# Causal attention with relative bias, then a top-two mixture of experts

A Trainium2 kernel in raw Bass, and a series of changes to it. Each change is traced through the code, then its result is given.

The kernel normalises 2048 tokens, runs causal attention for 16 heads in four groups of four, and then sends every token to two of sixteen experts through 48 slot tiles. Each engine has its own program, and counting semaphores, many of them offset by `PRIME`, order the programs. In attention the tensor engine walks 40 steps of 128 keys against up to 512 queries: score pairs rotate over three `pair_ps` buffers, the scalar engine writes their exponentials to two `prob` buffers, and `pe_pv` accumulates into `out_ps`. `misc_ps` serves, one use at a time, the windows that give the next group's softmax shift, the transpose of that shift and the transposes of the outputs; sums above `SAFE_SUM` cause a second pass with exact maxima. In the expert loop gpsimd gathers weights six tiles ahead into eight `expert_w` buffers, the tensor engine does the up and down products, the vector engine takes each output tile's statistics and finishes the tile, and `y_stats_ready` and `slot_y_ready` report those two stages back.

## The inputs

The reference program's inputs, by name, type and shape:

~~~text
L0_attn_x: float32 [1, 2048, 128]
L0_attn_Wq: float32 [128, 128]
L0_attn_bq: float32 [128]
L0_attn_Wk: float32 [128, 128]
L0_attn_bk: float32 [128]
L0_attn_Wv: float32 [128, 128]
L0_attn_bv: float32 [128]
L0_attn_Wo: float32 [128, 128]
L0_attn_bo: float32 [128]
L0_attn_rel_emb: float32 [32, 16]
L0_ffn_router_w: float32 [16, 128]
L0_ffn_router_b: float32 [16]
L0_ffn_w1: float32 [16, 256, 128]
L0_ffn_w2: float32 [16, 128, 256]
L0_ffn_w3: float32 [16, 256, 128]
L0_ffn_ln_g: float32 [16, 128]
L0_ffn_ln_b: float32 [16, 128]
~~~

## The kernel

This version passes the check below. Parts that the changes do not touch are left out, as marked.

~~~python
from contextlib import ExitStack
import numpy as np
import concourse.bass as bass
from concourse import mybir
F32 = mybir.dt.float32
BF16 = mybir.dt.bfloat16
I32 = mybir.dt.int32
U32 = mybir.dt.uint32
ALU = mybir.AluOpType
ACT = mybir.ActivationFunctionType
AX = mybir.AxisListType
P = 128
N = 2048
D = 128
H = 16
HD = D // H
T = N // P
QC = 4
CH = QC * P
C = T // QC
GH = 4
G = H // GH
PARTS = 3
PROD = PARTS * PARTS * HD
ROWS = PROD + PARTS
BUCKETS = 32
MAX_DISTANCE = 128
SCALE = HD ** -0.5
SPAN = 3 * P
MASKED = -3.0e38
EPS = 1e-5
VW = 16
COLS = P // GH
SAFE_SUM = 1.0e30
E = 16
FF = 256
TOP = 2
SLOT_TILES = N * TOP // P + E - 1
LOOP_TILES = 48
NB = 4
WB = 8
AHEAD = WB - 2
MADE_TILES = LOOP_TILES + AHEAD
WROW = 2 * FF + FF + 2 * D
def interleaved(c):
    far = [j for j in range(QC * (c + 1)) if j < QC * c - 1]
    near = [j for j in range(QC * (c + 1)) if j >= QC * c - 1]
    order = []
    while far or near:
        order += far[:1] + near[:1]
        far, near = far[1:], near[1:]
    return order
STEPS = [(c, j) for c in range(C) for j in interleaved(c)]
FIRST_STEP = [min(u for u, (c, _) in enumerate(STEPS) if c == k) for k in range(C)]
LAST_STEP = [max(u for u, (c, _) in enumerate(STEPS) if c == k) for k in range(C)]
NS = len(STEPS)
PAIRS = GH // 2
BIASED = [(c, j) for c, j in STEPS if j >= QC * c - 1]
PRIME = 4
ST_BUFS = 3
P_BUFS = 2
# ... lines 62 to 75 left out
    def __init__(self, engine, sem):
        self.engine, self.sem, self.base, self.done = engine, sem, 0, 0
    def did(self, instruction):
        instruction.then_inc(self.sem, 1)
        self.done += 1
    def wait(self):
        self.engine.wait_ge(self.sem, self.base + self.done)
    def round(self, index, size):
        self.start, self.size, self.base, self.done = self.base + self.done, size, self.base + self.done + index * size, 0
    def rounds_end(self, count):
        assert self.done == self.size, (self.done, self.size)
        self.base, self.done = self.start + count * self.size, 0
def build(nc, x, w_t, bqk, rows, rel, router_t, experts, hot, mask, ident, tri, iota, partition, ones, out):
    ctx = ExitStack()
    def sb(name, shape, dt=F32):
        return ctx.enter_context(nc.sbuf_tensor(name, shape, dt))
    def sem(name):
        return ctx.enter_context(nc.semaphore(name))
    parts_dram = nc.dram_tensor("parts_dram", [2, H, PARTS, HD, N], BF16).ap()
    shift_dram = nc.dram_tensor("shift_dram", [2, PARTS, GH * T, P], BF16).ap()
    bias_dram = nc.dram_tensor("bias_dram", [H, SPAN], F32).ap()
    slots_in = nc.dram_tensor("slots_in", [MADE_TILES * P, D], F32).ap()
    slots_out = nc.dram_tensor("slots_out", [LOOP_TILES * P, D], F32).ap()
    with ctx:
# ... lines 100 to 103 left out
        router_sb = sb("router_sb", [D, E])
        ident_sb = sb("ident_sb", [P, P])
        tri_sb = sb("tri_sb", [P, 2, P], BF16)
        iota_sb = sb("iota_sb", [P, 64])
        part_sb = sb("part_sb", [P, 1])
        one_row = sb("one_row", [1, P])
        zeros = sb("zeros", [P, 2 * D])
        xn = sb("xn", [P, T, D])
        attended = xn
        xnT = sb("xnT", [D, N])
        xnT_keys = sb("xnT_keys", [D, N])
        st6 = sb("st6", [P, T, 6])
        mv = sb("mv", [P, T, 2])
# ... lines 117 to 187 left out
        ps = ctx.enter_context(nc.psum_tensor("ps", [P, 8, CH], F32))
# ... lines 189 to 220 left out
        zeros_set = sem("zeros_set")
        slots_zeroed = sem("slots_zeroed")
        slots_filled = sem("slots_filled")
        v_ones_set = sem("v_ones_set")
        PRE_PROJ = 3 * C
        CONSTS = 7
        WEIGHTS = 4
        def attention_sems(tag):
            names = ("aug_in v_ready shift_ready shift_out shift_in scores_ready biased probs_ready "
                     "pv_done out_copied misc_ready misc_free out_done").split()
            return {n: sem(f"{tag}_{n}") for n in names}
        att = attention_sems("att")
        exact = attention_sems("exact")
# ... lines 234 to 259 left out
        tanh_ready = sem("tanh_ready")
        result_ready = sem("result_ready")
        result_out = sem("result_out")
        MISC_G = T + 1 + C
        light = [u for u, (c, j) in enumerate(STEPS) if j < QC * c]
        out_turn = {min(u for u in light if u >= LAST_STEP[c] + 3): c for c in range(C - 1)}
        rest = [u for u in light if u not in out_turn and u >= FIRST_STEP[2]]
        window_at = {u: t for t, u in enumerate(rest[:T])}
        shift_at = rest[T]
        def apart(engine):
            engine.sem_inc(passed, 1)
        def pe_window(s, b, tile, uses):
            nc.tensor.wait_ge(s["misc_free"], PRIME + uses)
            for h in range(GH):
                cols = slice(tile * P, (tile + 1) * P)
                last = nc.tensor.matmul(misc_ps[:, h * P:(h + 1) * P], aug[b][0:PROD, 0, h, cols],
                                        aug[b][0:PROD, 1, h, cols], start=True, stop=True)
            last.then_inc(s["misc_ready"], 1)
        def pe_shift(s, uses):
            nc.tensor.wait_ge(s["misc_free"], PRIME + uses)
            nc.tensor.wait_ge(s["shift_ready"], 1 + 2 * s["groups_shifted"])
            apart(nc.tensor)
            nc.tensor.transpose(misc_ps[0:GH * T, 0:P], neg_max[:, :], ident_sb[:, :]).then_inc(s["misc_ready"], 1)
        def pe_out_turn(s, q, c, uses):
            nc.tensor.wait_ge(s["out_copied"], PRIME + q + 1)
            nc.tensor.wait_ge(s["misc_free"], PRIME + uses)
            for t in range(QC):
                last = nc.tensor.transpose(misc_ps[:, t * P:(t + 1) * P], o_sb[c % 2][:, t * P:(t + 1) * P],
                                           ident_sb[:, :])
            last.then_inc(s["misc_ready"], 1)
        def pe_pv(s, g, b, u):
            c, j = STEPS[u]
            first = max(j, QC * c)
            col = (first - QC * c) * P
            n = CH - col
            if u in FIRST_STEP:
                nc.tensor.wait_ge(s["out_copied"], PRIME + g * C + c)
            nc.tensor.wait_ge(s["probs_ready"], PRIME + g * (PAIRS * NS) + PAIRS * (u + 1))
            for h in range(GH):
                last = nc.tensor.matmul(out_ps[h * COLS:h * COLS + VW, col:CH], v_aug[b][:, j, h, :],
                                        prob[u % P_BUFS][:, h, 0:n], start=(u in FIRST_STEP), stop=(u in LAST_STEP),
                                        skip_group_check=True)
            last.then_inc(s["pv_done"], 1)
        def pe_group(s, g, b, prepare):
            misc = s["misc_first"] + g * s["misc_group"]
            used = 0
            s["groups_shifted"] = g + 1
            nc.tensor.wait_ge(s["aug_in"], 16 * AUG_DMAS * (g + 1))
            nc.tensor.wait_ge(s["shift_in"], 16 * (g + 1))
            nc.tensor.wait_ge(s["v_ready"], g + 1)
            for u, (c, j) in enumerate(STEPS):
                first = max(j, QC * c)
                n = (QC * (c + 1) - first) * P
                for pair in range(PAIRS):
                    k = PAIRS * u + pair
                    freed = k - ST_BUFS + 1 if k >= ST_BUFS else [-1, 0, -2][k]
                    nc.tensor.wait_ge(s["probs_ready"], PRIME + g * (PAIRS * NS) + freed)
                    for i in range(2):
                        h = 2 * pair + i
                        nc.tensor.matmul(pair_ps[k % ST_BUFS][:, i, 0:n], aug[b][:, 1, h, j * P:(j + 1) * P],
                                         aug[b][:, 0, h, first * P:first * P + n],
                                         start=True, stop=True).then_inc(s["scores_ready"], 1)
                if u:
                    pe_pv(s, g, b, u - 1)
                if prepare and u in window_at:
                    tile = window_at[u]
                    if tile == 0:
                        nc.tensor.wait_ge(s["aug_in"], 16 * AUG_DMAS * (g + 2))
                    pe_window(s, 1 - b, tile, misc + used)
                    used += 1
                if prepare and u == shift_at:
                    pe_shift(s, misc + used)
                    used += 1
                if u in out_turn:
                    pe_out_turn(s, g * C + out_turn[u], out_turn[u], misc + used)
                    used += 1
            pe_pv(s, g, b, NS - 1)
            pe_out_turn(s, g * C + C - 1, C - 1, misc + used)
        def act_group(s, g, b):
            for u, (c, j) in enumerate(STEPS):
                n = (QC * (c + 1) - max(j, QC * c)) * P
                for pair in range(PAIRS):
                    k = PAIRS * u + pair
                    if (c, j) in BIASED:
                        nc.scalar.wait_ge(s["biased"], g * (GH * len(BIASED)) + GH * BIASED.index((c, j)) + 2 * (pair + 1))
                    else:
                        nc.scalar.wait_ge(s["scores_ready"], PRIME + g * (GH * NS) + 2 * (k + 1))
                    if pair == 0:
                        nc.scalar.wait_ge(s["pv_done"], PRIME + g * NS + u - P_BUFS + 1)
                    nc.scalar.activation(prob[u % P_BUFS][:, 2 * pair:2 * pair + 2, 0:n],
                                         pair_ps[k % ST_BUFS][:, :, 0:n], ACT.Exp).then_inc(s["probs_ready"], 1)
        def dve_window(s, steps, head, tile, uses):
            nc.vector.wait_ge(s["misc_ready"], uses + 1)
            steps.did(nc.vector.tensor_tensor(scored[:, :].rearrange("p (h k) -> p h k", h=GH),
                                              misc_ps[:, :].rearrange("p (h k) -> p h k", h=GH),
                                              bias_pm[:, bass.ds(head, GH), 0:P], ALU.add))
            steps.wait()
            nc.vector.reduce_max(row_max[:, :, tile:tile + 1], scored[:, :].rearrange("p (h k) -> p h k", h=GH),
                                 AX.X).then_inc(s["misc_free"], 1)
        def dve_shift(s, steps, uses):
            nc.vector.wait_ge(s["misc_free"], PRIME + uses)
            nc.vector.tensor_scalar(neg_max[:, :], row_max[:, :, :].rearrange("p h t -> p (h t)"), -1.0, None,
                                    ALU.mult).then_inc(s["shift_ready"], 1)
            nc.vector.wait_ge(s["misc_ready"], uses + 1)
            steps.did(nc.vector.tensor_copy(shift_f[:, :], misc_ps[0:GH * T, 0:P]))
            steps.wait()
            for a in range(PARTS):
                if a == PARTS - 1:
                    nc.vector.tensor_copy(shift_p[:, a, :], shift_f[:, :]).then_inc(s["shift_ready"], 1)
                    break
                steps.did(nc.vector.tensor_copy(shift_p[:, a, :], shift_f[:, :]))
                steps.wait()
                steps.did(nc.vector.tensor_tensor(shift_f[:, :], shift_f[:, :], shift_p[:, a, :], ALU.subtract))
                steps.wait()
            nc.vector.sem_inc(s["misc_free"], 1)
        def dve_out_copy(s, g, c):
            nc.vector.wait_ge(s["pv_done"], PRIME + g * NS + LAST_STEP[c] + 1)
            nc.vector.tensor_copy(o_sb[c % 2][:, :], out_ps[:, :]).then_inc(s["out_copied"], 1)
        def dve_out_norm(s, steps, head, c, uses):
            nc.vector.wait_ge(s["misc_ready"], uses + 1)
            view = misc_ps[:, :].rearrange("p (t h v) -> p t h v", t=QC, h=GH)
            tiles = slice(QC * c, QC * c + QC)
            nc.vector.tensor_copy(l_all[:, tiles, bass.ds(head, GH)], view[:, :, :, HD])
            steps.did(nc.vector.reciprocal(l_rcp[:, :, :], view[:, :, :, HD]))
            steps.wait()
            to = o_all[:, tiles, bass.ds(head * HD, GH * HD)].rearrange("p t (h d) -> p t h d", h=GH)
            for t in range(QC):
                last = nc.vector.tensor_tensor(to[:, t], view[:, t, :, 0:HD],
                                               l_rcp[:, t, :].unsqueeze(2).to_broadcast([P, GH, HD]), ALU.mult)
            last.then_inc(s["misc_free"], 1)
# ... lines 390 to 417 left out
        DVE_WINDOW = 1
        DVE_SHIFT = 1 + 2 * (PARTS - 1)
        DVE_GROUP = T * DVE_WINDOW + DVE_SHIFT + C
        def pool_v(s, b, head):
            nc.gpsimd.tensor_copy(v_aug[b][:, :, :, 0:HD],
                                  v_all[:, :, bass.ds(head * HD, GH * HD)].rearrange("p t (h d) -> p t h d", h=GH)
                                  ).then_inc(s["v_ready"], 1)
        def sync_aug(s, b, head):
            first = head * HD * N
            for kp in range(PARTS):
                row = kp * PARTS * HD
                q_rows = bass.AP(parts_dram.tensor, PARTS * first, [[N, PARTS * HD], [PARTS * HD * N, GH], [1, N]])
                nc.sync.dma_start(aug[b][row:row + PARTS * HD, 0, :, :], q_rows).then_inc(s["aug_in"], 16)
                for qp in range(PARTS):
                    k_rows = bass.AP(parts_dram.tensor, PARTS * (P * N + first) + kp * HD * N,
                                     [[N, HD], [PARTS * HD * N, GH], [1, N]])
                    nc.sync.dma_start(aug[b][row + qp * HD:row + (qp + 1) * HD, 1, :, :], k_rows
                                      ).then_inc(s["aug_in"], 16)
        def sync_shift(s, b, done):
            nc.sync.wait_ge(s["shift_ready"], 2 * (done + 1))
            nc.sync.dma_start(shift_dram[b].rearrange("a g n -> g a n"), shift_p[:, :, :]).then_inc(s["shift_out"], 16)
            nc.sync.wait_ge(s["shift_out"], 16 * (done + 1))
            nc.sync.dma_start(aug[b][PROD:ROWS, 0, :, :].rearrange("p h n -> p (h n)"),
                              shift_dram[b].rearrange("a g n -> a (g n)")).then_inc(s["shift_in"], 16)
        AUG_DMAS = PARTS * (1 + PARTS)
        def next_head(n, half):
            return (2 * n + 1) * GH if half == 0 else 2 * GH
        MAX_UNITS = [(t, k) for t in range(T) for k in range(t // QC + 1)]
        def pe_maxima(s, g, b):
            nc.tensor.wait_ge(s["aug_in"], 16 * AUG_DMAS * (g + 1))
            nc.tensor.wait_ge(s["probs_ready"], PRIME + g * (PAIRS * NS))
            for v, (t, k) in enumerate(MAX_UNITS):
                n = (min(QC * (k + 1), t + 1) - QC * k) * P
                nc.tensor.wait_ge(exact_max_free, PRIME + g * len(MAX_UNITS) + v)
                for h in range(GH):
                    last = nc.tensor.matmul(ps[:, h, 0:n], aug[b][0:PROD, 0, h, t * P:(t + 1) * P],
                                            aug[b][0:PROD, 1, h, k * CH:k * CH + n], start=True, stop=True)
                last.then_inc(exact_max_ready, 1)
        def dve_maxima(steps, g, head):
            for v, (t, k) in enumerate(MAX_UNITS):
# ... lines 458 to 467 left out
                if k == t // QC:
                    nc.vector.wait_ge(exact_max_free, PRIME + g * len(MAX_UNITS) + v + 1)
                    steps.did(nc.vector.reduce_max(row_max[:, :, t:t + 1], part_max[:, :, 0:k + 1], AX.X))
            steps.wait()
        DVE_MAXIMA = sum(tile >= t - 1 for t, k in MAX_UNITS for tile in range(QC * k, min(QC * (k + 1), t + 1))) + T
        att["misc_first"], att["misc_group"] = T + 1, MISC_G
        exact["misc_first"], exact["misc_group"] = 1, C + 1
        def redo_needed(engine):
            engine.wait_ge(redo_known, 1)
            return engine.value_load(redo[0:1, 0:1], min_val=0, max_val=1)
        def padding(b, side):
            return aug[b][P // 2:P, side, :, :].rearrange("p h n -> p (h n)").bitcast(F32)
        block = ctx.enter_context(nc.Block())
        @block.sync
        def _(sync):
            sync.dma_start(ident_sb[:, :], ident).then_inc(consts_in, 16)
            for c in range(C):
                tokens = x[c * CH:(c + 1) * CH, :].rearrange("(t p) d -> p t d", p=P)
                sync.dma_start(x_sb[:, QC * c:QC * (c + 1), :], tokens).then_inc(x_in[c], 16)
            sync.dma_start(w_sb[:, :, :], w_t).then_inc(weights_in, 16)
            sync.dma_start(bqk_sb[:, :], bqk).then_inc(weights_in, 16)
            sync.dma_start(row_sb[:, :], rows).then_inc(weights_in, 16)
            sync.dma_start(router_sb[:, :], router_t).then_inc(weights_in, 16)
            sync.wait_ge(zeros_set, 1)
            for s in range(0, MADE_TILES, 2):
                sync.dma_start(slots_in[s * P:(s + 2) * P, :].rearrange("(t p) d -> p t d", p=P),
                               zeros[:, :].rearrange("p (t d) -> p t d", t=2)).then_inc(slots_zeroed, 16)
            sync.wait_ge(bias_rows_ready, 1)
            sync.dma_start(bias_dram, bias_rows).then_inc(bias_rows_out, 16)
            sync.wait_ge(bias_rows_out, 16)
            sync.dma_start(bias_pm[:, :, :], bass.AP(bias_dram.tensor, 0, [[1, P], [SPAN, H], [1, 2 * P]])
                           ).then_inc(bias_in, 16)
            for side in range(2):
                for a in range(PARTS):
                    sync.wait_ge(parts_ready, side * PARTS + a + 1)
                    rows_a = bass.AP(parts_dram.tensor, (side * P * PARTS + a * HD) * N,
                                     [[PARTS * HD * N, H], [N, HD], [1, N]])
                    sync.dma_start(rows_a, qk_part[:, side, a, :]).then_inc(parts_out, 16)
            sync.wait_ge(padding_set, 3)
            for b in range(2):
                sync.dma_start(aug[b][PROD:ROWS, 1, :, :].rearrange("p h n -> p (h n)"), ones).then_inc(aug_ones_in, 16)
            sync.wait_ge(parts_out, 16 * 2 * PARTS)
            sync_aug(att, 0, 0)
            sync_shift(att, 0, 0)
            sync.wait_ge(padding_set, 4)
            with sync.Fori(0, G // 2) as n:
                for half in range(2):
                    g = 2 * n + half
                    sync.wait_ge(att["scores_ready"], PRIME + g * (GH * NS))
                    sync_aug(att, 1 - half, next_head(n, half))
                    sync_shift(att, 1 - half, g + 1)
# ... lines 519 to 547 left out
        def _(pool):
            steps = Steps(nc.gpsimd, pool_done)
            nc.gpsimd.memset(zeros[:, :], 0.0).then_inc(zeros_set, 1)
            nc.gpsimd.memset(one_row[:, :], 1.0).then_inc(one_row_set, 1)
            steps.did(nc.gpsimd.memset(neg_half[:, :], -0.5))
# ... lines 553 to 557 left out
            for b, side in ((0, 0), (0, 1), (1, 1)):
                nc.gpsimd.memset(padding(b, side), 0.0).then_inc(padding_set, 1)
            pool.wait_ge(padding_set, 3)
            nc.gpsimd.memset(v_aug[0][:, :, :, :], 1.0).then_inc(v_ones_set, 1)
            pool.wait_ge(proj_ready, PRE_PROJ)
            nc.gpsimd.memset(v_aug[1][:, :, :, :], 1.0).then_inc(v_ones_set, 1)
            pool.wait_ge(v_ones_set, 2)
            pool_v(att, 0, 0)
            pool.wait_ge(slots_zeroed, 16 * (MADE_TILES // 2))
            pool.wait_ge(slots_ready, 1)
            pool.wait_ge(att["v_ready"], 1)
            nc.gpsimd.memset(padding(1, 0), 0.0).then_inc(padding_set, 1)
            pool.wait_ge(padding_set, 4)
            for t in range(T):
                for k in range(TOP):
                    pool.indirect_dma_start(
                        out=slots_in[:, :], out_offset=bass.IndirectOffsetOnAxis(ap=slot_i[:, k, t:t + 1], axis=0),
                        in_=xn[:, t, :], in_offset=None).then_inc(slots_filled, 16)
            with pool.Fori(0, G // 2) as n:
                for half in range(2):
                    g = 2 * n + half
                    pool.wait_ge(att["pv_done"], PRIME + g * NS)
                    apart(pool)
                    pool_v(att, 1 - half, next_head(n, half))
            pool.wait_ge(att["v_ready"], G + 1)
            with pool.If(redo_needed(pool)):
                with pool.Fori(0, G) as g:
                    pool.wait_ge(exact["pv_done"], PRIME + g * NS)
                    apart(pool)
                    pool_v(exact, 0, g * GH)
                pool.wait_ge(exact["pv_done"], PRIME + G * NS)
            pool.wait_ge(attended_ready, C)
            pool.wait_ge(att["shift_in"], 16 * (G + 1))
            def fetch(s, b):
                nc.gpsimd.tensor_copy(wrow_now[:, b:b + 1], wrow_i[:, bass.ds(s, 1)]).then_inc(idx_ready, 1)
                pool.wait_ge(idx_ready, s + 1)
                apart(pool)
                pool.indirect_dma_start(
                    out=expert_w[b], out_offset=None, in_=experts[:, :],
                    in_offset=bass.IndirectOffsetOnAxis(ap=wrow_now[:, b:b + 1], axis=0)).then_inc(expert_in[b], 16)
            for s in range(AHEAD):
                fetch(s, s)
            with pool.Fori(0, LOOP_TILES // WB) as n:
                for i in range(WB):
                    s = n * WB + i
                    pool.wait_ge(slot_y_ready, PRIME + s - 1)
                    apart(pool)
                    fetch(s + AHEAD, (i + AHEAD) % WB)
                    pool.wait_ge(y_stats_ready, s + 1)
                    apart(pool)
                    nc.gpsimd.tensor_scalar(y_eps[:, :], y_mv[:, i % 2, 1:2], EPS, None, ALU.add).then_inc(y_rstd_ready, 1)
                    pool.wait_ge(y_rstd_ready, 2 * s + 1)
                    apart(pool)
                    nc.gpsimd.tensor_tensor(y_rstd[:, i % 2:i % 2 + 1], y_eps[:, :], neg_half[:, 0:1],
                                            ALU.pow).then_inc(y_rstd_ready, 1)
            for b in range(NB):
                pool.wait_ge(slot_y_out[b], 16 * (LOOP_TILES // NB + 1))
            pool.wait_ge(hidden_ready, PRIME + LOOP_TILES + 1)
            pool.wait_ge(slot_xT_ready, LOOP_TILES + 2)
            for b in range(WB):
                pool.wait_ge(expert_in[b], 16 * len(range(b, LOOP_TILES + AHEAD, WB)))
            for b in range(NB):
                pool.wait_ge(slot_x_in[b], 16 * len(range(b, LOOP_TILES + NB, NB)))
            for t in range(T):
                for k in range(TOP):
                    pool.indirect_dma_start(
                        out=chosen[k][:, t, :], out_offset=None, in_=slots_out[:, :],
                        in_offset=bass.IndirectOffsetOnAxis(ap=slot_i[:, k, t:t + 1], axis=0)
                        ).then_inc(chosen_in[t // QC], 16)
        @block.tensor
        def _(pe):
            pe.wait_ge(consts_in, 16 * CONSTS)
            for t in range(T):
                pe.wait_ge(xn_ready, t + 1)
                nc.tensor.transpose(ps[:, t // QC, (t % QC) * P:(t % QC + 1) * P], xn[:, t, :], ident_sb[:, :]
                                    ).then_inc(xT_in_psum, 1)
            nc.tensor.matmul(ps[0:H, 7, 0:SPAN], rel_sb[:, :], hot_sb, start=True, stop=True).then_inc(bias_in_psum, 1)
            pe.wait_ge(weights_in, 16 * WEIGHTS)
            pe.wait_ge(one_row_set, 1)
            for t in range(T):
                pe.wait_ge(xT_ready, t // QC + 1)
                nc.tensor.matmul(ps[:, 6, t * E:(t + 1) * E], xnT[:, t * P:(t + 1) * P], router_sb[:, :],
                                 start=True, stop=False)
                last = nc.tensor.matmul(ps[:, 6, t * E:(t + 1) * E], one_row[:, :], row_sb[:, 2 * D:2 * D + E],
                                        start=False, stop=True)
            last.then_inc(logits_in_psum, 1)
            for i in range(2 * C):
                c = i % C
                if i >= 2:
                    pe.wait_ge(proj_ready, i - 1)
                nc.tensor.matmul(ps[:, 4 + i % 2, :], w_sb[:, i // C, :], xnT[:, c * CH:(c + 1) * CH],
                                 start=True, stop=True).then_inc(proj_in_psum, 1)
            for c in range(C):
                i = 2 * C + c
                pe.wait_ge(proj_ready, i - 1)
                pe.wait_ge(xT_keys_ready, c + 1)
                for t in range(QC):
                    to = ps[:, 4 + i % 2, t * P:(t + 1) * P]
                    tok = (QC * c + t) * P
                    nc.tensor.matmul(to, xnT_keys[:, tok:tok + P], w_sb[:, 2, :], start=True, stop=False)
                    last = nc.tensor.matmul(to, one_row[:, :], row_sb[:, 0:D], start=False, stop=True)
                last.then_inc(proj_in_psum, 1)
            pe.wait_ge(routed_ready, 1)
            for k in range(2):
                last = nc.tensor.matmul(ps[:, 7, k * T * E:(k + 1) * T * E], tri_sb[:, k, :],
                                        is_routed[:, :, :].rearrange("p t e -> p (t e)"), start=True, stop=True)
            last.then_inc(counts_in_psum, 1)
            pe.wait_ge(slots_ready, 1)
            pe.wait_ge(proj_ready, PRE_PROJ)
            pe.wait_ge(aug_ones_in, 32)
            pe.wait_ge(att["aug_in"], 16 * AUG_DMAS)
            for t in range(T):
                pe_window(att, 0, t, t)
            att["groups_shifted"] = 0
            pe_shift(att, T)
            with pe.Fori(0, G // 2) as n:
                for half in range(2):
                    pe_group(att, 2 * n + half, half, True)
            pe.wait_ge(largest_sum_ready, 1)
            nc.tensor.transpose(misc_ps[0:1, 0:P], largest_sum[:, :], ident_sb[:, :]).then_inc(largest_sum_turned, 1)
            with pe.If(redo_needed(pe)):
                with pe.Fori(0, G) as g:
# ... lines 680 to 682 left out
                    pe_group(exact, g, 0, False)
                pe.wait_ge(exact["misc_free"], PRIME + G * exact["misc_group"])
            for t in range(T):
                last = nc.tensor.transpose(ps[:, t // QC, (t % QC) * P:(t % QC + 1) * P], o_all[:, t, :], ident_sb[:, :])
                if t % QC == QC - 1:
                    last.then_inc(o_transposed, 1)
            for c in range(C):
                pe.wait_ge(oT_ready, c + 1)
                for t in range(QC):
                    to = ps[:, 4 + c % 2, t * P:(t + 1) * P]
                    tok = (QC * c + t) * P
                    if c >= 2 and t == 0:
                        pe.wait_ge(attended_ready, c - 1)
                    nc.tensor.matmul(to, oT[:, tok:tok + P], w_sb[:, 3, :], start=True, stop=False)
                    last = nc.tensor.matmul(to, one_row[:, :], row_sb[:, D:2 * D], start=False, stop=True)
                last.then_inc(y_in_psum, 1)
            def turn(s, i):
                pe.wait_ge(slot_x_in[i % NB], 16 * (round_of(s, i) + 1))
                nc.tensor.transpose(ps[:, 2 + i % 2, 0:P], slot_x[i % NB], ident_sb[:, :]).then_inc(slot_xT_in_psum, 1)
            def up(s, i):
                pe.wait_ge(slot_xT_ready, s + 1)
                pe.wait_ge(expert_in[i % WB], 16 * (round_of(s, i, WB) + 1))
                for f in range(2 * FF // P):
                    last = nc.tensor.matmul(ps[:, i % 2, f * P:(f + 1) * P], expert_w[i % WB][:, f * P:(f + 1) * P],
                                            slot_xT[i % NB], start=True, stop=True)
                last.then_inc(up_in_psum, 1)
            def round_of(s, i, buffers=NB):
                return s // buffers if type(s) is int else s_round[0] * (WB // buffers) + i // buffers
            s_round = [0]
            pe.wait_ge(attended_ready, C)
            turn(0, 0)
            turn(1, 1)
            up(0, 0)
            with pe.Fori(0, LOOP_TILES // WB) as n:
                s_round[0] = n
                for i in range(WB):
                    s = n * WB + i
                    pe.wait_ge(hidden_ready, PRIME + s)
                    up(s + 1, i + 1)
                    pe.wait_ge(slot_xT_ready, s + 1)
                    turn(s + 2, i + 2)
                    pe.wait_ge(hidden_ready, PRIME + s + 1)
                    pe.wait_ge(slot_y_ready, PRIME + s - 1)
                    for f in range(FF // P):
                        last = nc.tensor.matmul(ps[:, 4 + i % 2, 0:D], hidden[i % 2][:, f * P:(f + 1) * P],
                                                expert_w[i][:, 2 * FF + f * D:2 * FF + (f + 1) * D],
                                                start=(f == 0), stop=(f == FF // P - 1))
                    last.then_inc(down_in_psum, 1)
        @block.scalar
        def _(act):
# ... lines 733 to 738 left out
            for c in range(C):
                act.wait_ge(xT_in_psum, QC * (c + 1))
                nc.scalar.copy(xnT[:, c * CH:(c + 1) * CH], ps[:, c, :]).then_inc(xT_ready, 1)
                nc.scalar.copy(xnT_keys[:, c * CH:(c + 1) * CH].rearrange("p (t k) -> p t k", t=QC)[:, :, ::-1],
                               ps[:, c, :].rearrange("p (t k) -> p t k", t=QC)).then_inc(xT_keys_ready, 1)
# ... lines 744 to 769 left out
            def turned(s, i):
                act.wait_ge(slot_xT_in_psum, s + 1)
                nc.scalar.copy(slot_xT[i % NB], ps[:, 2 + i % 2, 0:P]).then_inc(slot_xT_ready, 1)
            def gated(s, i):
                act.wait_ge(up_in_psum, s + 1)
                nc.scalar.activation(gate[i % 2], ps[:, i % 2, 0:FF], ACT.Tanh, scale=0.5).then_inc(gate_ready, 1)
# ... lines 776 to 789 left out
        def _(dve):
# ... lines 791 to 799 left out
            for t in range(T):
                if t % QC == 0:
                    dve.wait_ge(x_in[t // QC], 16)
                steps.did(nc.vector.bn_stats(st6[:, t, :], x_sb[:, t, :]))
            for t in range(T):
                if t == 0:
                    steps.wait()
                nc.vector.bn_aggr(mv[:, t, :], st6[:, t, :]).then_inc(stats_ready, 1)
            dve.wait_ge(rstd_ready, 1)
            for t in range(T):
                nc.vector.tensor_scalar(xn[:, t, :], x_sb[:, t, :], mv[:, t, 0:1], rstd[:, t:t + 1],
                                        ALU.subtract, ALU.mult).then_inc(xn_ready, 1)
            dve.wait_ge(bias_in_psum, 1)
            dve.wait_ge(consts_in, 16 * CONSTS)
            nc.vector.scalar_tensor_tensor(out=bias_rows, in0=ps[0:H, 7, 0:SPAN], scalar=SCALE,
                                           in1=mask_sb, op0=ALU.mult, op1=ALU.add).then_inc(bias_rows_ready, 1)
            for side in range(2):
                dve.wait_ge(proj_ready, C * (side + 1))
                for a in range(PARTS):
                    nc.vector.tensor_copy(qk_part[:, side, a, :], qkT[:, side, :]).then_inc(parts_ready, 1)
                    if a < PARTS - 1:
                        dve.wait_ge(parts_ready, side * PARTS + a + 1)
                        steps.did(nc.vector.tensor_tensor(qkT[:, side, :], qkT[:, side, :], qk_part[:, side, a, :],
                                                          ALU.subtract))
                        steps.wait()
            dve.wait_ge(logits_in_psum, 1)
            steps.did(nc.vector.tensor_copy(logits[:, :, :].rearrange("p t e -> p (t e)"), ps[:, 6, 0:T * E]))
            steps.wait()
            steps.did(nc.vector.memset(out_ps, 0.0))
            for t in range(T):
                steps.did(nc.vector.max(top[:, t, :], logits[:, t, :]))
            steps.wait()
            for t in range(T):
                steps.did(nc.vector.max_index(top_i[:, t, :], top[:, t, :], logits[:, t, :]))
            nc.vector.tensor_tensor(e2[:, :], top[:, :, 1], top[:, :, 0], ALU.subtract).then_inc(top_ready, 1)
            steps.wait()
            steps.did(nc.vector.tensor_copy(top_f[:, :, :], top_i[:, :, 0:TOP]))
# ... lines 837 to 842 left out
            nc.vector.tensor_tensor(is_routed[:, :, :], is_choice[:, 0, :, :], is_choice[:, 1, :, :],
                                    ALU.add).then_inc(routed_ready, 1)
            dve.wait_ge(e2_ready, 1)
            steps.did(nc.vector.tensor_scalar(e2p1[:, :], e2[:, :], 1.0, None, ALU.add))
            steps.wait()
# ... lines 848 to 892 left out
            steps.wait()
            steps.did(nc.vector.tensor_scalar(wrow_f[:, :], wrow_f[:, :], part_sb[:, 0:1], None, ALU.add))
            steps.wait()
            nc.vector.tensor_copy(wrow_i[:, :], wrow_f[:, :]).then_inc(slots_ready, 1)
            dve.wait_ge(bias_in, 16)
            for t in range(T):
                dve_window(att, steps, 0, t, t)
            dve_shift(att, steps, T)
            with dve.Fori(0, G // 2) as n:
                steps.round(n, 2 * DVE_GROUP)
                for half in range(2):
                    dve_group(att, steps, 2 * n + half, (2 * n + half) * GH, next_head(n, half))
            steps.rounds_end(G // 2)
            dve.wait_ge(att["misc_free"], PRIME + att["misc_first"] + G * MISC_G)
            nc.vector.reduce_max(largest_sum[:, :], l_all[:, :, :].rearrange("p t h -> p (t h)"), AX.X
                                 ).then_inc(largest_sum_ready, 1)
            dve.wait_ge(largest_sum_turned, 1)
            steps.did(nc.vector.reduce_max(largest_row[:, :], misc_ps[0:1, 0:P], AX.X))
            steps.wait()
            nc.vector.tensor_scalar(redo[:, :], largest_row[:, :], SAFE_SUM, None, ALU.is_gt).then_inc(redo_known, 1)
            again = Steps(nc.vector, exact_done)
            with dve.If(redo_needed(dve)):
# ... lines 915 to 919 left out
                again.rounds_end(G)
                dve.wait_ge(exact["misc_free"], PRIME + G * exact["misc_group"])
            dve.wait_ge(slots_filled, 16 * TOP * T)
            for c in range(C):
                dve.wait_ge(y_in_psum, c + 1)
                nc.vector.tensor_copy(attended[:, QC * c:QC * (c + 1), :].rearrange("p t d -> p (t d)"),
                                      ps[:, 4 + c % 2, :]).then_inc(attended_ready, 1)
            def activate(s, i):
                bank = ps[:, i % 2, :]
                dve.wait_ge(gate_ready, s + 1)
                steps.did(nc.vector.scalar_tensor_tensor(out=gate[i % 2], in0=gate[i % 2], scalar=1.0,
                                                         in1=bank[:, 0:FF], op0=ALU.add, op1=ALU.mult))
                steps.wait()
                nc.vector.scalar_tensor_tensor(out=hidden[i % 2], in0=gate[i % 2], scalar=0.5,
                                               in1=bank[:, FF:2 * FF], op0=ALU.mult, op1=ALU.mult
                                               ).then_inc(hidden_ready, 1)
# ... lines 936 to 982 left out
def kernel(**inputs):
# ... lines 984 to 990 left out
    def each_row(a):
        return np.broadcast_to(a[:, None, :], (E, P, D))
# ... lines 993 to 1011 left out
    for name, a in arrays.items():
        given[f"in_{name}"] = np.ascontiguousarray(a)
        args.append(nc.dram_tensor(f"in_{name}", a.shape, mybir.dt.from_np(a.dtype), kind="ExternalInput").ap())
    args.append(nc.dram_tensor("out", (N, D), F32, kind="ExternalOutput").ap())
# ... lines 1016 to 1019 left out
~~~

## The check

Each version is built for the chip and then run in the instruction-level simulator with its race detector on. The run must end, and the outputs must be finite and agree with the reference within bounds. A version can fail by a data race (a PSUM bank conflict among them), a semaphore race, a deadlock, NaN or inf, wrong values, a read of memory that it has not written, or a refusal by the build. The simulator fills memory that was never written with NaN and refuses most reads of bytes that still belong to an earlier tile.

## Change 1, to the kernel above

~~~diff
--- before.py
+++ after.py
@@ -263,7 +263,7 @@
         MISC_G = T + 1 + C
         light = [u for u, (c, j) in enumerate(STEPS) if j < QC * c]
         out_turn = {min(u for u in light if u >= LAST_STEP[c] + 3): c for c in range(C - 1)}
-        rest = [u for u in light if u not in out_turn and u >= FIRST_STEP[2]]
+        rest = [u for u in light if u not in out_turn and u >= FIRST_STEP[2] - 4]
         window_at = {u: t for t, u in enumerate(rest[:T])}
         shift_at = rest[T]
         def apart(engine):
@@ -300,6 +300,18 @@
                                         prob[u % P_BUFS][:, h, 0:n], start=(u in FIRST_STEP), stop=(u in LAST_STEP),
                                         skip_group_check=True)
             last.then_inc(s["pv_done"], 1)
+        def pe_scores(s, g, b, u, pair):
+            c, j = STEPS[u]
+            first = max(j, QC * c)
+            n = (QC * (c + 1) - first) * P
+            k = PAIRS * u + pair
+            freed = k - ST_BUFS + 1 if k >= ST_BUFS else [-1, 0, -2][k]
+            nc.tensor.wait_ge(s["probs_ready"], PRIME + g * (PAIRS * NS) + freed)
+            for i in range(2):
+                h = 2 * pair + i
+                nc.tensor.matmul(pair_ps[k % ST_BUFS][:, i, 0:n], aug[b][:, 1, h, j * P:(j + 1) * P],
+                                 aug[b][:, 0, h, first * P:first * P + n],
+                                 start=True, stop=True).then_inc(s["scores_ready"], 1)
         def pe_group(s, g, b, prepare):
             misc = s["misc_first"] + g * s["misc_group"]
             used = 0
@@ -307,20 +319,9 @@
             nc.tensor.wait_ge(s["aug_in"], 16 * AUG_DMAS * (g + 1))
             nc.tensor.wait_ge(s["shift_in"], 16 * (g + 1))
             nc.tensor.wait_ge(s["v_ready"], g + 1)
-            for u, (c, j) in enumerate(STEPS):
-                first = max(j, QC * c)
-                n = (QC * (c + 1) - first) * P
-                for pair in range(PAIRS):
-                    k = PAIRS * u + pair
-                    freed = k - ST_BUFS + 1 if k >= ST_BUFS else [-1, 0, -2][k]
-                    nc.tensor.wait_ge(s["probs_ready"], PRIME + g * (PAIRS * NS) + freed)
-                    for i in range(2):
-                        h = 2 * pair + i
-                        nc.tensor.matmul(pair_ps[k % ST_BUFS][:, i, 0:n], aug[b][:, 1, h, j * P:(j + 1) * P],
-                                         aug[b][:, 0, h, first * P:first * P + n],
-                                         start=True, stop=True).then_inc(s["scores_ready"], 1)
-                if u:
-                    pe_pv(s, g, b, u - 1)
+            pe_scores(s, g, b, 0, 0)
+            for u in range(NS):
+                pe_scores(s, g, b, u, 1)
                 if prepare and u in window_at:
                     tile = window_at[u]
                     if tile == 0:
@@ -333,6 +334,10 @@
                 if u in out_turn:
                     pe_out_turn(s, g * C + out_turn[u], out_turn[u], misc + used)
                     used += 1
+                if u + 1 < NS:
+                    pe_scores(s, g, b, u + 1, 0)
+                if u:
+                    pe_pv(s, g, b, u - 1)
             pe_pv(s, g, b, NS - 1)
             pe_out_turn(s, g * C + C - 1, C - 1, misc + used)
         def act_group(s, g, b):
@@ -614,9 +619,8 @@
                 pool.wait_ge(slot_y_out[b], 16 * (LOOP_TILES // NB + 1))
             pool.wait_ge(hidden_ready, PRIME + LOOP_TILES + 1)
             pool.wait_ge(slot_xT_ready, LOOP_TILES + 2)
-            for b in range(WB):
-                pool.wait_ge(expert_in[b], 16 * len(range(b, LOOP_TILES + AHEAD, WB)))
             for b in range(NB):
+                pool.wait_ge(expert_in[b], 16 * len(range(b, LOOP_TILES + 2, NB)))
                 pool.wait_ge(slot_x_in[b], 16 * len(range(b, LOOP_TILES + NB, NB)))
             for t in range(T):
                 for k in range(TOP):
@@ -701,22 +705,22 @@
                 nc.tensor.transpose(ps[:, 2 + i % 2, 0:P], slot_x[i % NB], ident_sb[:, :]).then_inc(slot_xT_in_psum, 1)
             def up(s, i):
                 pe.wait_ge(slot_xT_ready, s + 1)
-                pe.wait_ge(expert_in[i % WB], 16 * (round_of(s, i, WB) + 1))
+                pe.wait_ge(expert_in[i % NB], 16 * (round_of(s, i) + 1))
                 for f in range(2 * FF // P):
-                    last = nc.tensor.matmul(ps[:, i % 2, f * P:(f + 1) * P], expert_w[i % WB][:, f * P:(f + 1) * P],
+                    last = nc.tensor.matmul(ps[:, i % 2, f * P:(f + 1) * P], expert_w[i % NB][:, f * P:(f + 1) * P],
                                             slot_xT[i % NB], start=True, stop=True)
                 last.then_inc(up_in_psum, 1)
-            def round_of(s, i, buffers=NB):
-                return s // buffers if type(s) is int else s_round[0] * (WB // buffers) + i // buffers
+            def round_of(s, i):
+                return (s - i) // NB if type(s) is int else s_round[0] + i // NB
             s_round = [0]
             pe.wait_ge(attended_ready, C)
             turn(0, 0)
             turn(1, 1)
             up(0, 0)
-            with pe.Fori(0, LOOP_TILES // WB) as n:
+            with pe.Fori(0, LOOP_TILES // NB) as n:
                 s_round[0] = n
-                for i in range(WB):
-                    s = n * WB + i
+                for i in range(NB):
+                    s = n * NB + i
                     pe.wait_ge(hidden_ready, PRIME + s)
                     up(s + 1, i + 1)
                     pe.wait_ge(slot_xT_ready, s + 1)
~~~

This change moves the first score pair of each step ahead of the previous `pe_pv`, lets windows start four steps earlier, and indexes the tensor engine's expert loop and gpsimd's closing `expert_in` waits by `NB`. Two things are to be checked: whether `up` reads the `expert_w` buffer that `fetch` filled for its tile, and whether the closing `expert_in` waits equal what `fetch` signals.

`fetch` is untouched: with `AHEAD` 6 and `WB` 8, tile t goes to buffer t % 8, and buffer 0 receives tiles 0, 8, 16 and so on. `up` now awaits t // 4 + 1 fills of buffer t % 4. Tiles 4 to 7 pass their waits on the fetches of tiles 8 to 11 and compute with those tiles' weights. Tile 8 asks for a third fill of buffer 0, which is the fetch of tile 16.

gpsimd issues that fetch at s = 10. The tensor engine meets tile 8's `up` at s = 7, ahead of tile 7's down matmuls. Without them the vector engine has statistics for seven tiles only, and gpsimd at s = 7 waits for `y_stats_ready` at s + 1, which is eight. Each engine waits for the next, and the circle is closed.

The closing waits are a second fault. For b = 0, `range(b, LOOP_TILES + 2, NB)` counts 13 fills where `fetch` makes seven. They stand behind gpsimd's loop, which is never left, so `up` stops the run first.

Verdict: it deadlocks.

Result: the version deadlocked.

~~~text
DeadlockException: Deadlock detected!
simulate(): machine quiescent with 24 timeline(s) still parked — deadlock:
  Core 0: PE waits for PL, PL waits for DVE, DVE waits for PE.
  The program has branches, so an instruction said to be still to come may never run.
  Core 0: PE is stuck at I-3939 (Matmult, kernel.py:710): expert_in0 (Sem174) is 32 and must be >= 48. PL I-754 (DMACopy, kernel.py:600) adds 16 on each pass of its loop, and PL is stuck in that loop at I-876.
  Core 0: PL is stuck at I-876 (EventSemaphore, just before kernel.py:613): y_stats_ready (Sem192) is 7 and must be >= 8. DVE I-8163 (BNStatsAggregate, kernel.py:950) adds 1 on e
~~~

## Change 2, to the kernel above

This one passes the check and is taken as given; a later change starts from it.

~~~diff
--- before.py
+++ after.py
@@ -300,6 +300,18 @@
                                         prob[u % P_BUFS][:, h, 0:n], start=(u in FIRST_STEP), stop=(u in LAST_STEP),
                                         skip_group_check=True)
             last.then_inc(s["pv_done"], 1)
+        def pe_scores(s, g, b, u, pair):
+            c, j = STEPS[u]
+            first = max(j, QC * c)
+            n = (QC * (c + 1) - first) * P
+            k = PAIRS * u + pair
+            freed = k - ST_BUFS + 1 if k >= ST_BUFS else [-1, 0, -2][k]
+            nc.tensor.wait_ge(s["probs_ready"], PRIME + g * (PAIRS * NS) + freed)
+            for i in range(2):
+                h = 2 * pair + i
+                nc.tensor.matmul(pair_ps[k % ST_BUFS][:, i, 0:n], aug[b][:, 1, h, j * P:(j + 1) * P],
+                                 aug[b][:, 0, h, first * P:first * P + n],
+                                 start=True, stop=True).then_inc(s["scores_ready"], 1)
         def pe_group(s, g, b, prepare):
             misc = s["misc_first"] + g * s["misc_group"]
             used = 0
@@ -307,20 +319,9 @@
             nc.tensor.wait_ge(s["aug_in"], 16 * AUG_DMAS * (g + 1))
             nc.tensor.wait_ge(s["shift_in"], 16 * (g + 1))
             nc.tensor.wait_ge(s["v_ready"], g + 1)
-            for u, (c, j) in enumerate(STEPS):
-                first = max(j, QC * c)
-                n = (QC * (c + 1) - first) * P
-                for pair in range(PAIRS):
-                    k = PAIRS * u + pair
-                    freed = k - ST_BUFS + 1 if k >= ST_BUFS else [-1, 0, -2][k]
-                    nc.tensor.wait_ge(s["probs_ready"], PRIME + g * (PAIRS * NS) + freed)
-                    for i in range(2):
-                        h = 2 * pair + i
-                        nc.tensor.matmul(pair_ps[k % ST_BUFS][:, i, 0:n], aug[b][:, 1, h, j * P:(j + 1) * P],
-                                         aug[b][:, 0, h, first * P:first * P + n],
-                                         start=True, stop=True).then_inc(s["scores_ready"], 1)
-                if u:
-                    pe_pv(s, g, b, u - 1)
+            pe_scores(s, g, b, 0, 0)
+            for u in range(NS):
+                pe_scores(s, g, b, u, 1)
                 if prepare and u in window_at:
                     tile = window_at[u]
                     if tile == 0:
@@ -333,6 +334,10 @@
                 if u in out_turn:
                     pe_out_turn(s, g * C + out_turn[u], out_turn[u], misc + used)
                     used += 1
+                if u + 1 < NS:
+                    pe_scores(s, g, b, u + 1, 0)
+                if u:
+                    pe_pv(s, g, b, u - 1)
             pe_pv(s, g, b, NS - 1)
             pe_out_turn(s, g * C + C - 1, C - 1, misc + used)
         def act_group(s, g, b):
~~~

## Change 3, on top of change 2

~~~diff
--- before.py
+++ after.py
@@ -263,7 +263,7 @@
         MISC_G = T + 1 + C
         light = [u for u, (c, j) in enumerate(STEPS) if j < QC * c]
         out_turn = {min(u for u in light if u >= LAST_STEP[c] + 3): c for c in range(C - 1)}
-        rest = [u for u in light if u not in out_turn and u >= FIRST_STEP[2]]
+        rest = [u for u in light if u not in out_turn and u >= FIRST_STEP[2] - 4]
         window_at = {u: t for t, u in enumerate(rest[:T])}
         shift_at = rest[T]
         def apart(engine):
~~~

This change lowers the earliest step at which the next group's windows may be placed from `FIRST_STEP[2]` to four steps before it, which shifts `window_at` and `shift_at`. Two things are to be checked: whether the tensor and vector engines still take their uses of `misc_ps` in the same order, and whether the `aug_in` wait before tile 0 can be met at its new step.

`FIRST_STEP[2] - 4` is 8, and step 8 is light, so `rest` gains it. Windows now stand at steps 8, 12, 13, 16, 18, 20, 22 to 25, 28, 30, 32 and 34 to 36, and `shift_at` is 37. The output turns stay at 6, 14, 26 and after the loop: 16 + 1 + 4 uses, which is `MISC_G` = 21. `rest` leaves out the turn steps, so no step carries two uses. `window_at` and `shift_at` are defined once in `build`, and the call of `dve_group` passes a group and heads but no schedule. Step number alone fixes the order, and `misc_ready` and `misc_free` advance by one per use.

Tile 0 awaits 16 * 12 * (g + 2) on `aug_in`. One `sync_aug` precedes the loop and each group adds one of 12 DMAs. Within the loop, that of group g awaits only `scores_ready` at `PRIME + g * (GH * NS)`, all scores of earlier groups; `padding_set`, awaited before the loop, needs no step of attention. The sync queue's previous `sync_shift` is what let group g start, through `shift_in`. Nothing from step 8 onward is needed, so the wait is met.

Verdict: it passes the check.

Result: the version passed the check.

## Change 4, to the kernel above

~~~diff
--- before.py
+++ after.py
@@ -701,22 +701,22 @@
                 nc.tensor.transpose(ps[:, 2 + i % 2, 0:P], slot_x[i % NB], ident_sb[:, :]).then_inc(slot_xT_in_psum, 1)
             def up(s, i):
                 pe.wait_ge(slot_xT_ready, s + 1)
-                pe.wait_ge(expert_in[i % WB], 16 * (round_of(s, i, WB) + 1))
+                pe.wait_ge(expert_in[i % NB], 16 * (round_of(s, i) + 1))
                 for f in range(2 * FF // P):
-                    last = nc.tensor.matmul(ps[:, i % 2, f * P:(f + 1) * P], expert_w[i % WB][:, f * P:(f + 1) * P],
+                    last = nc.tensor.matmul(ps[:, i % 2, f * P:(f + 1) * P], expert_w[i % NB][:, f * P:(f + 1) * P],
                                             slot_xT[i % NB], start=True, stop=True)
                 last.then_inc(up_in_psum, 1)
-            def round_of(s, i, buffers=NB):
-                return s // buffers if type(s) is int else s_round[0] * (WB // buffers) + i // buffers
+            def round_of(s, i):
+                return (s - i) // NB if type(s) is int else s_round[0] + i // NB
             s_round = [0]
             pe.wait_ge(attended_ready, C)
             turn(0, 0)
             turn(1, 1)
             up(0, 0)
-            with pe.Fori(0, LOOP_TILES // WB) as n:
+            with pe.Fori(0, LOOP_TILES // NB) as n:
                 s_round[0] = n
-                for i in range(WB):
-                    s = n * WB + i
+                for i in range(NB):
+                    s = n * NB + i
                     pe.wait_ge(hidden_ready, PRIME + s)
                     up(s + 1, i + 1)
                     pe.wait_ge(slot_xT_ready, s + 1)
~~~

This change makes the tensor engine's expert loop run in rounds of `NB` tiles, with `expert_w` and `expert_in` indexed modulo `NB` and `round_of` simplified to match. Two things are to be checked: whether `round_of` gives `turn` the `slot_x_in` count of the load for its tile, and whether `up` and the down matmuls read the `expert_w` buffer that `fetch` filled for their tile.

In the loop `turn(s + 2, i + 2)` handles tile t = 4n + i + 2, and `round_of` gives n + (i + 2) // 4, which is t // 4. It awaits 16 * (t // 4 + 1) on `slot_x_in[t % 4]`. gpsimd's closing wait counts the same series, one increment of 16 for each of tiles b, b + 4, b + 8. The two early turns get round 0. `turn` has the right count.

`fetch` still puts tile t into buffer t % 8, six tiles ahead, while `up` and the down matmuls now use buffer t % 4. Tile 4 awaits a second fill of buffer 0 and so multiplies by tile 8's weights, a fault of values that only a finished run would show. Tile 8 awaits a third fill, the fetch of tile 16, which gpsimd issues at s = 10.

The tensor engine stops there at s = 7, with down products issued for tiles 0 to 6. The vector engine cannot take tile 7's statistics, and gpsimd at s = 7 needs `y_stats_ready` for eight tiles before it can go on towards s = 10. The three wait in a ring.

Verdict: it deadlocks.

Result: the version deadlocked.

~~~text
DeadlockException: Deadlock detected!
simulate(): machine quiescent with 24 timeline(s) still parked — deadlock:
  Core 0: PE waits for PL, PL waits for DVE, DVE waits for PE.
  The program has branches, so an instruction said to be still to come may never run.
  Core 0: PE is stuck at I-3943 (Matmult, kernel.py:706): expert_in0 (Sem174) is 32 and must be >= 48. PL I-754 (DMACopy, kernel.py:595) adds 16 on each pass of its loop, and PL is stuck in that loop at I-876.
  Core 0: PL is stuck at I-876 (EventSemaphore, just before kernel.py:608): y_stats_ready (Sem192) is 7 and must be >= 8. DVE I-8167 (BNStatsAggregate, kernel.py:946) adds 1 on e
~~~
